# A change to a kernel

A Trainium2 kernel in raw Bass. Each change is traced through the code before it is run; then its result is given, and at the end why.

## The inputs

From the reference program:

~~~python
kernel_name = 'mk_cond_seq_d2_seqx_r2_d04e05'
~~~

The reference program's inputs, by name, type and shape:

~~~text
x: float32 [2, 2048, 512]
itok_B_34_63: int32 [2]
fside_Bx16xSxS_0: float32 [2, 16, 2048, 2048]
condB_theta: float32 [2]
condB_phi: float32 [2]
mask_Bx1xSxS_bk0: bool [2, 1, 2048, 2048]
L0_cond_W_ada: float32 [512, 1024]
L0_cond_b_ada: float32 [1024]
L0_cond_Wq: float32 [512, 512]
L0_cond_bq: float32 [512]
L0_cond_Wk: float32 [512, 512]
L0_cond_bk: float32 [512]
L0_cond_Wv: float32 [512, 512]
L0_cond_bv: float32 [512]
L0_cond_Wo: float32 [512, 512]
L0_cond_bo: float32 [512]
L0_cond_W1: float32 [512, 2048]
L0_cond_b1: float32 [2048]
L0_cond_W2: float32 [2048, 512]
L0_cond_b2: float32 [512]
L0_cond_g2: float32 [512]
L0_cond_beta2: float32 [512]
~~~

## The kernel

This version passes the check below. Parts that the changes do not touch are left out, as marked.

~~~python
import math
from contextlib import ExitStack
import numpy as np
import concourse.bass as bass
from concourse import mybir
F32 = mybir.dt.float32
F32R = mybir.dt.float32r
BF16 = mybir.dt.bfloat16
U8 = mybir.dt.uint8
I32 = mybir.dt.int32
ALU = mybir.AluOpType
ACT = mybir.ActivationFunctionType
AXIS_X = mybir.AxisListType.X
P = 128
B, S, D, F = 2, 2048, 512, 2048
H = 16
DH = D // H
DB = D // P
FB = F // P
TOK = 512
QT = TOK // P
# ... lines 22 to 26 left out
R = 2 * QT
TRIPS = B * S // (R * P) * H
# ... lines 29 to 35 left out
def chain(eng, sem, base):
    count = [0]
    def link(ins):
        count[0] += 1
        ins.then_inc(sem, 1)
        eng.wait_ge(sem, base + count[0])
    link.count = count
    return link
def phase_a(nc, sem, x, timestep, mask, theta, phi, W_ada, b_ada, Wq, bq, Wk, bk, Wv, bv, freqs,
            q_rows, k_rows, v_heads, xm_scratch, pen_scratch, ident, trig):
    with ExitStack() as ctx:
        def sb(name, shape, dt=F32):
            return ctx.enter_context(nc.sbuf_tensor(name, shape, dt))
# ... lines 49 to 71 left out
        std = sb("std", [P, QT])
        rstd = sb("rstd", [P, QT])
# ... lines 74 to 119 left out
        LN_LINKS, PART_LINKS = 4, 2 * DB
# ... lines 121 to 128 left out
        def _(pool):
            nc.gpsimd.memset(ident[:], 0.0).then_inc(const_ready, 1)
# ... lines 131 to 134 left out
        def _(sp):
            def row(v, n):
                return v.rearrange("(o n) -> o n", o=1).to_broadcast([P, n])
            sp.dma_start(freq[:], freqs.rearrange("(c p) -> p c", p=P), allow_slow_non_contiguous=True).then_inc(angles_in, 16)
            sp.dma_start(t_int[:], row(timestep, B)).then_inc(angles_in, 16)
            sp.dma_start(angle[:, 8:10], row(theta, B)).then_inc(angles_in, 16)
            sp.dma_start(angle[:, 10:12], row(phi, B)).then_inc(angles_in, 16)
            sp.dma_start(v_out[:], Wk.rearrange("(c p) n -> p c n", p=P)).then_inc(wk_in, 16)
            sp.dma_start(b_ada_all[:], row(b_ada, 2 * D)).then_inc(b_ada_in, 16)
# ... lines 144 to 147 left out
            sp.dma_start(bv_all[:], row(bv, D)).then_inc(bv_in, 16)
            sp.sem_inc(pen_stored, 16)
            for i in range(4):
                sp.sem_inc(stored[i], 16)
# ... lines 152 to 155 left out
            def tile(u):
                b, s = u // NS, u % NS
                for g in range(NG):
# ... lines 159 to 169 left out
                    if g < 2 * DB:
                        to = k_rows if g < DB else q_rows
                        parts = (part_hi, part_lo, part_lo, part_hi) if g < DB else (part_hi, part_lo, part_hi, part_lo)
# ... lines 173 to 175 left out
                    else:
                        sp.dma_start(v_heads[bass.ds(b * H, H), :, bass.ds((s * QT + i) * DH, DH)].rearrange("h p d -> p h d"),
                                     v_out[:, i, :].rearrange("p (h d) -> p h d", h=H)).then_inc(stored[i], 16)
# ... lines 179 to 187 left out
        def _(act):
            def load_x(u):
                act.dma_start(xin[:], x[bass.ds(u, 1)].rearrange("u (t p) n -> p (u t) n", p=P)).then_inc(x_in, 16)
            def load_mask(u):
                act.dma_start(mask_in[:], mask[bass.ds(u, 1)].rearrange("u (t p) n -> p (u t) n", p=P)).then_inc(mask_ld, 16)
            def permute(w, loaded):
                nc.scalar.copy(w[:].rearrange("p c (i d h) -> p (c i) d h", d=DH, h=4),
                               loaded.rearrange("p c (i h d) -> p (c i) d h", d=DH, h=4)).then_inc(by_dim_ready, 1)
            def spread(v):
                act.wait_ge(var_ready, v + 1)
                nc.scalar.activation(std[:], mean_var[:, :, 1], ACT.Sqrt, bias=eps_a[:]).then_inc(std_ready, 1)
            def copy_turned(v):
                for c in range(DB):
# ... lines 201 to 206 left out
                    nc.scalar.copy(xT[:, c, :], bankT[c][:]).then_inc(xt_ready, 1)
# ... lines 208 to 215 left out
            nc.scalar.copy(exact[:, 0, 0:P].rearrange("p (d h) -> p d h", h=4), by_dim(ident[:])).then_inc(by_dim_ready, 1)
            act.wait_ge(angles_ready, 1)
            nc.scalar.activation(trig[:], angle[:], ACT.Sin).then_inc(sines_ready, 1)
            act.wait_ge(sines_ready, 1)
            nc.scalar.activation(emb_sig[:], trig[:, 0:8], ACT.Sigmoid).then_inc(sines_ready, 1)
# ... lines 221 to 248 left out
        def _(dve):
            link = chain(dve, a_chain, 0)
# ... lines 251 to 274 left out
            nc.vector.tensor_copy(emb_wide[:], emb_act[:].rearrange("p (c o) -> p c o", o=1).to_broadcast([P, 8, P])).then_inc(emb_ready, 1)
# ... lines 276 to 278 left out
            def normalise(v, piece):
# ... lines 280 to 304 left out
                if piece == 5:
# ... lines 306 to 308 left out
                    dve.sem_inc(ln_chain, 1)
# ... lines 310 to 313 left out
            def modulation(b):
                dve.wait_ge(ada_ready, 2 * b + (1 if b == 0 else 2))
                nc.vector.scalar_tensor_tensor(out=scale1[:, b, :], in0=bankG[2 * b][:], scalar=1.0,
                                               in1=b_ada_all[:, 0:D], op0=ALU.add, op1=ALU.add).then_inc(ada_used, 1)
                dve.wait_ge(ada_ready, 2 * b + (2 if b == 0 else 3))
                nc.vector.tensor_tensor(shift[:, b, :], bankG[2 * b + 1][:], b_ada_all[:, D:2 * D], ALU.add).then_inc(ada_used, 1)
# ... lines 320 to 329 left out
            dve.sem_inc(proj_used, 4)
            dve.wait_ge(ada_used, 5)
            dve.wait_ge(bv_in, 16)
            def tile(u):
                link = chain(dve, part_chain, u * PART_LINKS)
                for g in range(NG):
# ... lines 336 to 338 left out
                    if g < 2 * DB:
                        bias, scale = (bias_col[:, 0], 1.0) if g < DB else (bias_col[:, 1], QSCALE)
                        nc.vector.tensor_scalar(exact[:, g % 2, :], bankG[i][:], bias[:, i:i + 1], scale, ALU.add, ALU.mult).then_inc(proj_used, 1)
# ... lines 342 to 344 left out
                    else:
                        nc.vector.tensor_tensor(v_out[:, i, :], bankG[i][:], bv_all[:], ALU.add).then_inc(proj_used, 1)
# ... lines 347 to 352 left out
        def _(pe):
# ... lines 354 to 391 left out
            pe.sem_inc(xt_psum, 4)
# ... lines 393 to 398 left out
                tile(u)
            tile(NU - 1)
class Programs:
    def __init__(self, sync, gpsimd, scalar, vector, tensor, left=None):
        self.sync, self.gpsimd, self.scalar, self.vector, self.tensor = sync, gpsimd, scalar, vector, tensor
# ... lines 404 to 414 stand in the diff
    CH = 2
    CW = S // CH
    N = 512
    QR = KB // 4
    PE_MASKED = 192
    POOL_MASKED = S - PE_MASKED
    GROUPS = B * S // (R * P)
    NT = TRIPS * R
    UNITS = TRIPS * 2
    assert QR * P == N
    def sb(name, shape, dt=F32):
        return ctx.enter_context(nc.sbuf_tensor(name, shape, dt))
    ring = sb("ring", [P, R, S])
    values = sb("values", [P, 2, KB, DH])
    penb = sb("penb", [P, R, S], BF16)
    probT = sb("probT", [P, 2, KB, TOK])
    low_part = sb("low_part", [P, R])
    low = sb("low", [P, R])
    ctxp = sb("ctxp", [P, TOK])
    identb = sb("identb", [P, P], BF16)
    with ExitStack() as rounded:
        keys = rounded.enter_context(nc.sbuf_tensor("keys", [P, 2, S], F32R))
        queries = rounded.enter_context(nc.sbuf_tensor("queries", [P, 2, TOK], F32R))
# ... lines 438 to 442 left out
    bias_in = [sem(f"bias_in{i}") for i in range(R)]
    pen_in = [sem(f"pen_in{i}") for i in range(R)]
# ... lines 445 to 448 left out
    masked = sem("masked")
    scored = sem("scored")
    added = sem("added")
    low_kept = sem("low_kept")
    exp_done = sem("exp_done")
    turned = sem("turned")
    out_act = sem("out_act")
    out_dve = sem("out_dve")
    pv_done = sem("pv_done")
    ctx_copied = sem("ctx_copied")
    ctx_stored = sem("ctx_stored")
    SCORED0, TURNED0, PV0 = 2 * R * CH, 4 * R, 2
    def turn_bank(t, n):
        return bankT[(0, 1, 2, 0)[n] if t % 2 == 0 else (2, 1, 0, 2)[n]]
    def sync(sp):
        def of_head(rows, b, h):
            group, member = b * DB + h // 4, h % 4
            return rows[bass.ds(group, 1)].rearrange("o (r m) n -> (o m) r n", m=4)[bass.ds(member, 1)].rearrange("o r n -> (o r) n")
        def load_head(b, pair, h, first):
            it = (b * (GROUPS // B) + pair) * H + h
            for j in range(R):
                i, hh, qt = it * R + j, j // QT, j % QT
                sp.wait_ge(turned, i * 4 + 4)
                sp.dma_start(ring[:, j, :], side[bass.ds(b * H + h, 1), bass.ds((pair * R + j) * P, P), :].rearrange("o q k -> (o q) k")).then_inc(bias_in[j], 16)
                if first:
                    sp.dma_start(penb[:, j, :], pen_scratch[bass.ds(b * NS + pair * 2 + hh, 1), :, qt * S:(qt + 1) * S].rearrange("o p n -> (o p) n")).then_inc(pen_in[j], 16)
                if j == 0:
                    sp.wait_ge(scored, it * R * CH + R * CH)
                    sp.dma_start(keys[:, bass.ds(it % 2, 1), :].rearrange("p o n -> p (o n)").bitcast(F32),
                                 of_head(k_rows, b, h)).then_inc(k_in, 16)
                if qt == 0:
                    sp.wait_ge(scored, it * R * CH + (R + QT * (1 + hh)) * CH)
                    sp.dma_start(queries[:, hh, :].bitcast(F32),
                                 of_head(q_rows, b, h)[:, bass.ds((pair * 2 + hh) * TOK, TOK)]).then_inc(q_in[hh], 16)
        with sp.Fori(0, B) as b:
            with sp.Fori(0, GROUPS // B) as pair:
                load_head(b, pair, 0, True)
                with sp.Fori(1, H) as h:
                    load_head(b, pair, h, False)
    def gpsimd(pool):
        with pool.Fori(0, GROUPS) as g:
            with pool.Fori(0, H) as h:
                for j in range(R):
                    pool.wait_ge(bias_in[j], (g * H + h) * 16 + 16)
                    pool.wait_ge(pen_in[j], g * 16 + 16)
                    nc.gpsimd.tensor_tensor(ring[:, j, 0:POOL_MASKED], ring[:, j, 0:POOL_MASKED], penb[:, j, 0:POOL_MASKED], ALU.add).then_inc(masked, 1)
    def known(v):
        return isinstance(v, int)
    def live(number, count):
        return not known(number) or 0 <= number < count
    def need(eng, s, v):
        if not known(v) or v > 0:
            eng.wait_ge(s, v)
    def trips(eng, step, after):
        for j in range(R):
            step(0, j)
# ... lines 505 to 510 stand in the diff
    def closing(it, j):
        return it * 2 - 2 if j < QT else it * 2 - 1
    def column(all_tiles, it, j):
        if known(it):
            return all_tiles[:, it, j:j + 1]
        return all_tiles[:, bass.ds(it, 1), j:j + 1].rearrange("p o n -> p (o n)")
    def vector(dve, after):
        nc.vector.tensor_copy(identb[:], ident[:]).then_inc(identb_ready, 1)
        def copy_quarter(it, j, n, lag):
            t, k = it * R + j - lag, (j - lag) % R
            hh, q = k // QT, k % QT
            if live(t, NT):
                dve.wait_ge(turned, TURNED0 + t * 4 + n + 1)
                if q == 0 and n == 2:
                    dve.wait_ge(pv_done, PV0 - 1 + (it * 2 if j == 2 else it * 2 + 1))
                nc.vector.tensor_copy(probT[:, hh, QR * n:QR * (n + 1), q * P:(q + 1) * P],
                                      turn_bank(k, n)[:].rearrange("p (c q) -> p c q", c=QR)).then_inc(out_dve, 1)
        def add(it, j, c):
            i = it * R + j
            if live(i, NT):
                dve.wait_ge(scored, SCORED0 + i * CH + c + 1)
                if c == 0:
                    dve.wait_ge(masked, i + 1)
                else:
                    dve.wait_ge(added, i * CH + c)
# ... lines 536 to 539 left out
                nc.vector.tensor_tensor_reduce(out=at, in0=scores[c][:], in1=at, scale=-1.0,
                                               scalar=low_part[:, j:j + 1] if c else -MASKED,
                                               op0=ALU.add, op1=ALU.min,
                                               accum_out=low[:, j:j + 1] if c else low_part[:, j:j + 1]).then_inc(added, 1)
# ... lines 544 to 549 left out
    def scalar(act, after):
        def load_values(it, hh):
            batch, h = it // (TRIPS // B), it % H
            act.dma_start(values[:, hh, :, :].rearrange("p k d -> p (k d)"),
                          v_heads[bass.ds(batch * H + h, 1)].rearrange("o p n -> (o p) n")).then_inc(v_in[hh], 16)
        act.sem_inc(ctx_stored, 16)
        load_values(0, 0)
        load_values(0, 1)
        def step(it, j):
            i = it * R + j
            if live(i - 1, NT):
                k, trip = (j - 1) % R, it if j else it - 1
                act.wait_ge(added, i * CH)
                if j == 0:
                    nc.scalar.copy(low_all[:, bass.ds(trip, 1), :].rearrange("p o n -> p (o n)"), low[:]).then_inc(low_kept, 1)
                nc.scalar.activation(ring[:, k, :], ring[:, k, :], ACT.Exp, bias=low[:, k:k + 1], scale=-1.0,
                                     accum_out=column(sums_all, trip, k)).then_inc(exp_done, 1)
            if live(i - 2, NT):
                k = (j - 2) % R
                hh, q = k // QT, k % QT
                for n in (0, 1):
                    act.wait_ge(turned, TURNED0 + (i - 2) * 4 + n + 1)
                    if q == 0 and n == 0:
                        act.wait_ge(pv_done, PV0 - 1 + (it * 2 if j == 2 else it * 2 + 1))
                    nc.scalar.copy(probT[:, hh, QR * n:QR * (n + 1), q * P:(q + 1) * P],
                                   turn_bank(k, n)[:].rearrange("p (c q) -> p c q", c=QR)).then_inc(out_act, 1)
            unit, hh = closing(it, j), 0 if j < QT else 1
            if j % QT == 1 and live(unit, UNITS):
                act.wait_ge(pv_done, PV0 + unit + 1)
                act.wait_ge(ctx_stored, unit * 16 + 16)
                nc.scalar.copy(ctxp[:], bank_ctx[:]).then_inc(ctx_copied, 1)
                if not known(it) or it < TRIPS:
                    load_values(it, hh)
# ... lines 583 to 589 stand in the diff
        pe.sem_inc(scored, SCORED0)
        pe.sem_inc(turned, TURNED0)
        pe.sem_inc(pv_done, PV0)
        pe.wait_ge(identb_ready, 1)
        def score(it, j, c):
            i, hh, q = it * R + j, j // QT, j % QT
            if live(i, NT):
                if j == 0 and c == 0:
                    pe.wait_ge(k_in, it * 16 + 16)
                if q == 0 and c == 0:
                    pe.wait_ge(q_in[hh], it * 16 + 16)
                need(pe, added, i * CH + c - 1)
            for n in range(CW // N):
                if n == CW // N - 1:
                    free_before_turn(it, j, c)
                if live(i, NT):
                    last = nc.tensor.matmul(scores[c][:, n * N:(n + 1) * N], queries[:, hh, q * P:(q + 1) * P],
                                            keys[:, bass.ds(it % 2, 1), c * CW + n * N:c * CW + (n + 1) * N].rearrange("p o n -> p (o n)"),
                                            start=True, stop=not (c == CH - 1 and n == CW // N - 1))
            if live(i, NT):
                if c == CH - 1:
                    pe.wait_ge(pen_in[j], (it // H) * 16 + 16)
                    last = nc.tensor.matmul(scores[c][:, CW - PE_MASKED:CW], identb[:], penb[:, j, POOL_MASKED:S],
                                            start=False, stop=True)
                last.then_inc(scored, 1)
        def free_before_turn(it, j, c):
            t = it * R + j - 2
            if live(t, NT):
                if c == 0:
                    pe.wait_ge(exp_done, t + 1)
                else:
                    need(pe, out_dve, t * 2 - 1)
        def turn(it, j, n):
# ... lines 623 to 636 left out
            if live(t, NT):
                last.then_inc(turned, 1)
# ... lines 639 to 641 left out
        def copied_before_weigh(it, j):
            n, unit, hh = weighed(it, j)
            if live(unit, UNITS):
                pe.wait_ge(out_act if n < 2 else out_dve, (unit * QT + QT - 1) * 2 + n % 2 + 1)
        def weigh(it, j):
            n, unit, hh = weighed(it, j)
            if live(unit, UNITS) and n == 0:
                pe.wait_ge(v_in[hh], it * 16 if j == 2 else it * 16 + 16)
                need(pe, ctx_copied, unit)
            for c in range(4):
                if live(unit, UNITS):
                    last = nc.tensor.matmul(bank_ctx[DH * c:DH * (c + 1), :], values[:, hh, QR * n + c, :],
                                            probT[:, hh, QR * n + c, :], start=(n == 0), stop=(n == 3))
            if live(unit, UNITS) and n == 3:
                last.then_inc(pv_done, 1)
# ... lines 657 to 659 left out
            turn(it, j, 0)
            turn(it, j, 1)
            weigh(it, j)
            turn(it, j, 2)
            turn(it, j, 3)
# ... lines 665 to 672 stand in the diff
        return ctx.enter_context(nc.sbuf_tensor(name, shape, dt))
    def f32(place):
        return place if place.dtype == F32 else place.bitcast(F32)
    def places(block, first, count):
        return f32(block[:, first:first + count, :]).rearrange("p r n -> p (r n)")
    ring, penb = left.ring, left.penb
    w1 = ring[:, 0:4, :]
    w2 = places(ring, 4, 4).rearrange("p (f n) -> p f n", n=D)
# ... lines 681 to 690 stand in the diff
    hn = early[:, 3 * DB * TOK:4 * DB * TOK].rearrange("p (t n) -> p t n", n=D)
    hT = late_half[:, 0:2 * DB * TOK].rearrange("p (a c n) -> p a c n", a=2, n=TOK)
    hidden = late_half[:, 2 * DB * TOK:3 * DB * TOK].rearrange("p (f n) -> p f n", n=TOK)
    y = late_half[:, 3 * DB * TOK:4 * DB * TOK].rearrange("p (t n) -> p t n", n=D)
    spare = f32(left.keys[:, 1, :])
    gate = spare[:, 0:2 * TOK].rearrange("p (a n) -> p a n", n=TOK)
    rot_a = spare[:, 2 * TOK:4 * TOK].rearrange("p (a n) -> p a n", n=D)
    rot_b = left.values[:].rearrange("p a k d -> p (a k d)").rearrange("p (a n) -> p a n", n=D)
    b1_col = sb("b1_col", [P, FB])
    b1_scaled = sb("b1_scaled", [P, FB])
# ... lines 701 to 708 stand in the diff
    rstd = sb("rstd_c", [P, QT])
    acc = [bank[:] for bank in left.bankT] + [left.bank_ctx[:]]
# ... lines 711 to 726 stand in the diff
    first_chain, first_var, first_std, first_hn = sem("first_chain"), sem("first_var"), sem("first_std"), sem("first_hn")
    c_chain = sem("c_chain")
    c_var, c_std = sem("c_var"), sem("c_std")
    hn_ready = sem("hn_ready")
    h_turned = sem("h_turned")
    hT_ready = sem("hT_ready")
# ... lines 733 to 737 left out
    rotated = sem("rotated")
    y_ready = sem("y_ready")
    y_stored = [sem(f"y_stored{i}") for i in range(2)]
    def need(eng, s, v):
        if not isinstance(v, int) or v > 0:
# ... lines 743 to 753 stand in the diff
            front(1, f)
        for f in range(FB + 2):
            ffn(1, f)
            front(2, f)
            late(0, f)
# ... lines 759 to 770 left out
    def sync(sp):
        def row(v):
            return v.rearrange("(o n) -> o n", o=1).to_broadcast([P, D])
        def after_scores(j):
            sp.wait_ge(left.scored, left.SCORED0 + (LAST + j + 1) * CH)
            sp.wait_ge(left.masked, LAST + j + 1)
# ... lines 777 to 785 stand in the diff
            sp.dma_start(w1[:, c, :], W1[c * P:(c + 1) * P, :]).then_inc(w1_in, 16)
        def load_w2(c):
            sp.dma_start(w2[:, 4 * c:4 * c + 4, :], W2.rearrange("(c p) n -> p c n", p=P)[:, 4 * c:4 * c + 4, :]).then_inc(w2_in, 16)
        sp.dma_start(b1_col[:], b1.rearrange("(c p) -> p c", p=P), allow_slow_non_contiguous=True).then_inc(vec_in, 16)
        sp.wait_ge(left.scored, left.SCORED0 + LAST * CH)
        sp.dma_start(wo, Wo.rearrange("(c p) n -> p c n", p=P)).then_inc(wo_in, 16)
        sp.wait_ge(left.ctx_stored, 16 + 2 * H * 16)
        after_scores(1)
        load_parts(first_parts[0], 0, 0, first_ld[0])
        after_turns(0)
# ... lines 796 to 802 stand in the diff
        load_xm(0)
        for c in (2, 3):
# ... lines 805 to 824 stand in the diff
            load(v)
    def gpsimd(pool):
        def add_parts(place, v, c):
# ... lines 828 to 836 stand in the diff
            pool.wait_ge(y_ready, u * QT + t + 1)
            pool.dma_start(out[bass.ds(u, 1), t * P:(t + 1) * P, :].rearrange("o p n -> (o p) n"),
                           rot_a[:, t % 2, :]).then_inc(y_stored[t % 2], 16)
# ... lines 840 to 855 stand in the diff
        for u in (NU - 2, NU - 1):
            for t in range(QT):
# ... lines 858 to 876 stand in the diff
        for c in range(DB):
# ... lines 878 to 885 stand in the diff
            if FB - DB <= f < FB:
                c = f - (FB - DB)
                act.wait_ge(h_turned, v * DB + c + 1)
                nc.scalar.copy(hT[:, bass.ds(v % 2, 1), c, :].rearrange("p o n -> p (o n)"), fore[c % 2]).then_inc(hT_ready, 1)
        def ffn(u, f):
            if isinstance(u, int) and u == 0 and f == 0:
                act.wait_ge(consts_ready, 1)
            if f < FB:
                act.wait_ge(up_done, u * FB + f + 1)
                act.wait_ge(hid_ready, u * FB + f + 3)
# ... lines 896 to 911 stand in the diff
                ins.then_inc(first_chain, 1)
                dve.wait_ge(first_chain, count[0])
# ... lines 914 to 939 stand in the diff
                dve.wait_ge(x2_ready, t + 1)
                dve.nop(nofuse=True)
                link(nc.vector.bn_stats(stats[:, t, :], x2[:, 0, t, :]))
                dve.nop(nofuse=True)
                nc.vector.bn_aggr(mean_var[:, t, :], stats[:, t, :]).then_inc(first_var, 1)
                dve.wait_ge(first_std, t + 1)
                link(nc.vector.reciprocal(rstd[:, t:t + 1], std[:, t:t + 1]))
                link(nc.vector.tensor_scalar(hn[:, t, :], x2[:, 0, t, :], mean_var[:, t, 0:1], rstd[:, t:t + 1], ALU.subtract, ALU.mult))
                link(nc.vector.tensor_tensor(hn[:, t, :], hn[:, t, :], g2_all, ALU.mult))
                nc.vector.tensor_tensor(hn[:, t, :], hn[:, t, :], beta2_all, ALU.add).then_inc(first_hn, 1)
            for t in range(QT):
                last = nc.vector.tensor_tensor(x2[:, 0, t, :], x2[:, 0, t, :], b2_all, ALU.add)
            link(last)
        def front(v, f):
            def link(ins, n):
# ... lines 955 to 974 stand in the diff
                nc.vector.tensor_tensor(x2_v[:, t, :], fore[t % 2], xm_in[:, t, :], ALU.add).then_inc(x2_ready, 1)
            if f == 9:
                dve.wait_ge(x2_ready, v * QT + QT)
# ... lines 978 to 999 stand in the diff
            if f == 12:
                for t in range(QT):
                    last = nc.vector.tensor_tensor(x2_v[:, t, :], x2_v[:, t, :], b2_all, ALU.add)
                link(last, LINKS)
        def ffn(u, f):
            if f < FB:
                dve.wait_ge(gate_ready, u * FB + f + 1)
                dve.wait_ge(down_done, u * FB + f + 1)
                nc.vector.scalar_tensor_tensor(out=hidden[:, f % 4, :], in0=up[f % 2], scalar=b1_col[:, f:f + 1],
                                               in1=gate[:, f % 2, :], op0=ALU.add, op1=ALU.mult).then_inc(hid_ready, 1)
            if f == FB + 1:
                dve.wait_ge(down_done, u * FB + FB + 4)
                for t in range(QT):
                    nc.vector.tensor_tensor(y[:, t, :], acc[t], of(x2, u)[:, t, :], ALU.add).then_inc(acc_read, 1)
        def late(u, t):
            if t < QT:
                dve.wait_ge(acc_read, u * QT + t + 5)
                need(dve, y_stored[t % 2], u * 32 + (t // 2) * 16)
                pairs = y[:, t, :].rearrange("p (n k e) -> p n k e", k=2, e=2)
                to_a = rot_a[:, t % 2, :].rearrange("p (n k e) -> p n k e", k=2, e=2)
                to_b = rot_b[:, t % 2, :].rearrange("p (n k e) -> p n k e", k=2, e=2)
                for k in range(2):
                    cos_k = cosines[:, bass.ds(u // NS, 1), k:k + 1].rearrange("p o n -> p (o n)")
                    sin_k = sines[:, bass.ds(u // NS, 1), k:k + 1].rearrange("p o n -> p (o n)")
                    nc.vector.tensor_scalar(to_a[:, :, k, :], pairs[:, :, k, :], cos_k, None, ALU.mult)
                    nc.vector.tensor_scalar(to_b[:, :, k, 0], pairs[:, :, k, 1], sin_k, None, ALU.mult)
# ... lines 1026 to 1045 stand in the diff
                last = nc.tensor.matmul(first_fore[t], ctxT[:, c, t * P:(t + 1) * P], wo[:, c, :], start=(c == 0), stop=(c == DB - 1))
            last.then_inc(wo_done, 1)
        def first_turn(t):
            pe.wait_ge(first_hn, t + 1)
            for c in range(DB):
                last = nc.tensor.transpose(acc[c][:, t * P:(t + 1) * P], hn[:, t, c * P:(c + 1) * P], ident[:])
# ... lines 1052 to 1069 stand in the diff
                    last = nc.tensor.matmul(fore[t % 2], ctxT[:, c, t * P:(t + 1) * P], wo[:, c, :], start=(c == 0), stop=(c == DB - 1))
                last.then_inc(wo_done, 1)
            elif FB - DB <= f < FB:
                c = f - (FB - DB)
                if c == 0:
                    pe.wait_ge(hn_ready, v)
                if c >= 2:
                    pe.wait_ge(hT_ready, v * DB + c - 1)
                for t in range(QT):
                    last = nc.tensor.transpose(fore[c % 2][:, t * P:(t + 1) * P], hn[:, t, c * P:(c + 1) * P], ident[:])
                last.then_inc(h_turned, 1)
        def ffn(u, f):
            if f == 0:
                pe.wait_ge(hT_ready, u * DB + DB)
                pe.wait_ge(w1_in, 64)
            if f < FB:
                pe.wait_ge(hid_ready, u * FB + f + 3)
                for c in range(DB):
                    last = nc.tensor.matmul(up[f % 2], w1[:, c, f * P:(f + 1) * P], hT[:, bass.ds(u % 2, 1), c, :].rearrange("p o n -> p (o n)"),
                                            start=(c == 0), stop=(c == DB - 1))
                last.then_inc(up_done, 1)
            if f >= 2:
                k = f - 2
                pe.wait_ge(hid_ready, u * FB + k + 5)
                if k == 0:
                    pe.wait_ge(w2_in, 64)
                    pe.wait_ge(acc_read, u * QT + 4)
                for t in range(QT):
# ... lines 1098 to 1107 stand in the diff
        first_wo(3)
        for t in range(1, QT):
            first_turn(t)
        supertiles(pe, ffn, front, nothing)
    return Programs(sync, gpsimd, scalar, vector, tensor, (scalar_between, vector_between, tensor_between))
def build(nc, a, out):
    q_rows = nc.dram_tensor("q_rows", (B * DB, 4 * P, S), F32, kind="Internal").ap()
    k_rows = nc.dram_tensor("k_rows", (B * DB, 4 * P, S), F32, kind="Internal").ap()
# ... lines 1116 to 1121 stand in the diff
            return ctx.enter_context(nc.semaphore(name))
        ident = ctx.enter_context(nc.sbuf_tensor("ident", [P, P], F32))
        sums_all = ctx.enter_context(nc.sbuf_tensor("sums_all", [P, TRIPS, R], F32))
        low_all = ctx.enter_context(nc.sbuf_tensor("low_all", [P, TRIPS, R], F32))
        trig = ctx.enter_context(nc.sbuf_tensor("trig", [P, 16], F32))
        phase_a(nc, sem, a["x"], a["itok_B_34_63"], a["mask_Bx1xSxS_bk0"], a["condB_theta"], a["condB_phi"],
                a["L0_cond_W_ada"], a["L0_cond_b_ada"], a["L0_cond_Wq"], a["L0_cond_bq"], a["L0_cond_Wk"], a["L0_cond_bk"],
                a["L0_cond_Wv"], a["L0_cond_bv"], a["freqs"], q_rows, k_rows, v_heads, xm_scratch, pen_scratch,
                ident, trig)
# ... lines 1131 to 1137 stand in the diff
        def _(sp):
            attention.sync(sp)
            final.sync(sp)
        @block.gpsimd
        def _(pool):
# ... lines 1143 to 1156 left out
_VECTORS = ["itok_B_34_63", "condB_theta", "condB_phi"] + ["L0_cond_" + n for n in
            ("W_ada", "b_ada", "Wq", "bq", "Wk", "bk", "Wv", "bv", "Wo", "bo", "W1", "b1", "W2", "b2", "g2", "beta2")]
def kernel(**inputs):
# ... lines 1160 to 1168 left out
    half = D // 2
# ... lines 1170 to 1175 left out
~~~

## The check

Each version is built for the chip and then run in the instruction-level simulator with its race detector on. The run must end, and the outputs must be finite and agree with the reference within bounds. A version can fail by a data race, a semaphore race, a deadlock, NaN or inf, wrong values, a read of memory that it has not written, or a refusal by the build. The simulator fills memory that was never written with NaN and refuses most reads of bytes that still belong to an earlier tile.

## Change 1, to the kernel above

~~~diff
--- before.py
+++ after.py
@@ -404,11 +404,11 @@
         self.left = left
 class Left:
     def __init__(self, ring, penb, probT, keys, queries, values, scores, bankT, bank_ctx,
-                 masked, scored, added, turned, pv_done, ctx_copied, ctx_stored, SCORED0, TURNED0, PV0):
+                 masked, scored, added, exp_done, turned, pv_done, ctx_copied, ctx_stored, SCORED0, TURNED0, PV0):
         self.ring, self.penb, self.probT = ring, penb, probT
         self.keys, self.queries, self.values = keys, queries, values
         self.scores, self.bankT, self.bank_ctx = scores, bankT, bank_ctx
-        self.masked, self.scored, self.added, self.turned = masked, scored, added, turned
+        self.masked, self.scored, self.added, self.exp_done, self.turned = masked, scored, added, exp_done, turned
         self.pv_done, self.ctx_copied, self.ctx_stored = pv_done, ctx_copied, ctx_stored
         self.SCORED0, self.TURNED0, self.PV0 = SCORED0, TURNED0, PV0
 def phase_b(nc, sem, ctx, side, q_rows, k_rows, v_heads, pen_scratch, ctx_scratch, ident, sums_all, low_all):
@@ -505,6 +505,7 @@
         with eng.Fori(1, TRIPS) as it:
             for j in range(R):
                 step(it, j)
+        after(-1)
         for j in range(R):
             step(TRIPS, j)
             after(j)
@@ -583,7 +584,7 @@
             if j % QT == 2 and live(unit, UNITS):
                 trip = it - 1
                 act.wait_ge(ctx_copied, unit + 1)
-                act.dma_start(ctx_scratch[bass.ds((trip // H) * 2 * H + hh * H + trip % H, 1)].rearrange("o p n -> (o p) n"),
+                act.dma_start(ctx_scratch[bass.ds((trip // H) * 2 * H + hh * H + trip % H, 1)].rearrange("o (d g) q -> (o g) d q", g=4),
                               ctxp[:]).then_inc(ctx_stored, 16)
         trips(act, step, after)
     def tensor(pe, after):
@@ -665,8 +666,9 @@
         trips(pe, step, after)
     return Programs(sync, gpsimd, scalar, vector, tensor,
                     Left(ring, penb, probT, keys_again, queries_again, values, scores, bankT, bank_ctx,
-                         masked, scored, added, turned, pv_done, ctx_copied, ctx_stored, SCORED0, TURNED0, PV0))
-def phase_c(nc, sem, ctx, left, ctx_scratch, xm_scratch, Wo, bo, W1, b1, W2, b2, g2, beta2, out, ident, trig, sums_all, low_all):
+                         masked, scored, added, exp_done, turned, pv_done, ctx_copied, ctx_stored, SCORED0, TURNED0, PV0))
+def phase_c(nc, sem, ctx, left, ctx_scratch, xm_scratch, Wo, bo, W1, b1, W2, b2, g2, beta2, out, ident, trig, sums_all, low_all,
+            recip_scratch):
     CH = 2
     LAST = (TRIPS - 1) * R
     def sb(name, shape, dt=F32):
@@ -681,10 +683,11 @@
     wo = f32(left.keys[:, 0, :]).rearrange("p (c n) -> p c n", n=D)
     parts = places(penb, 0, 4).rearrange("p (a k n) -> p a k n", a=2, n=TOK)
     xm_in = places(penb, 4, 2).rearrange("p (t n) -> p t n", n=D)
-    recip_wide = places(penb, 6, 1).rearrange("p (a t n) -> p a t n", a=2, n=P)
-    bo_all, b2_all = places(penb, 7, 1)[:, 0:D], places(penb, 7, 1)[:, D:2 * D]
-    g2_all, beta2_all = (f32(left.queries[:, i, :]) for i in range(2))
+    per_row = places(penb, 6, 1).rearrange("p (a n) -> p a n", n=TOK)
+    g2_all, beta2_all = places(penb, 7, 1)[:, 0:D], places(penb, 7, 1)[:, D:2 * D]
+    bo_all, b2_all = (left.queries[:, i, :] for i in range(2))
     first_parts = [parts[:, 0], parts[:, 1]] + [ring[:, i, :].rearrange("p (k n) -> p k n", n=TOK) for i in range(2)]
+    first_per_row = [per_row[:, 0], per_row[:, 1], ring[:, 4, 0:TOK], ring[:, 4, TOK:2 * TOK]]
     early, late_half = (left.probT[:, i].rearrange("p k n -> p (k n)") for i in range(2))
     ctxT = early[:, 0:DB * TOK].rearrange("p (c n) -> p c n", n=TOK)
     x2 = early[:, DB * TOK:3 * DB * TOK].rearrange("p (a t n) -> p a t n", a=2, n=D)
@@ -701,8 +704,6 @@
     eps_c = sb("eps_c", [P, 1])
     cosines = sb("cosines", [P, B, 2])
     sines = sb("sines", [P, B, 2])
-    undefined = sb("undefined", [P, H, QT])
-    recip = sb("recip", [P, H, QT])
     stats = sb("stats_c", [P, QT, 6])
     mean_var = sb("mean_var_c", [P, QT, 2])
     std = sb("std_c", [P, QT])
@@ -711,16 +712,21 @@
     fore = [left.scores[0][:, i * TOK:(i + 1) * TOK] for i in range(2)]
     up = [left.scores[1][:, i * TOK:(i + 1) * TOK] for i in range(2)]
     first_fore = fore + up
+    recip_rows, undefined = up
     vec_in = sem("vec_in")
     wo_in, w1_in, w2_in = sem("wo_in"), sem("w1_in"), sem("w2_in")
     consts_ready = sem("consts_ready")
+    bo_in = sem("bo_in")
     first_ld = [sem(f"first_ld{i}") for i in range(DB)]
+    per_row_ld = sem("per_row_ld")
     part_ld, xm_ld = [sem(f"part_ld{i}") for i in range(2)], sem("xm_ld")
     halved = sem("halved")
     summed = sem("summed")
+    recip_chain = sem("recip_chain")
     recip_ready = sem("recip_ready")
-    wide_ready = sem("wide_ready")
     recip_turned = sem("recip_turned")
+    recip_copied = sem("recip_copied")
+    recip_stored = sem("recip_stored")
     ctxT_ready = sem("ctxT_ready")
     wo_done = sem("wo_done")
     x2_ready = sem("x2_ready")
@@ -743,11 +749,10 @@
             eng.wait_ge(s, v)
     def of(buffer, u):
         return buffer[:, bass.ds(u % 2, 1)].rearrange("p o t n -> p (o t) n")
-    def in_unit(all_tiles, v):
-        by_group = all_tiles[:].rearrange("p (g h) (k t) -> p g k h t", h=H, t=QT)
-        if isinstance(v, int):
-            return by_group[:, v // 2, v % 2]
-        return by_group[:, bass.ds(v // 2, 1), bass.ds(v % 2, 1)].rearrange("p g k h t -> p (g k) h t")
+    GROUPS = TRIPS // H
+    GC = H * R
+    def of_groups(all_tiles, first, count):
+        return all_tiles[:, first * H:(first + count) * H, :].rearrange("p t r -> p (t r)")
     def supertiles(eng, ffn, front, late):
         for f in range(FB + 2):
             ffn(0, f)
@@ -777,9 +782,11 @@
         def after_turns(j):
             sp.wait_ge(left.turned, left.TURNED0 + (LAST + j + 1) * 4)
         def load_parts(to, v, c, signal):
-            for k in range(4):
-                sp.dma_start(to[DH * k:DH * (k + 1)],
-                             ctx_scratch[bass.ds(v * H + 4 * c + k, 1)].rearrange("o (g d) q -> d (o g) q", d=DH)).then_inc(signal, 16)
+            sp.dma_start(to.rearrange("p k n -> p (k n)"),
+                         ctx_scratch[bass.ds(v * H + 4 * c, 4)].rearrange("h (d g) q -> (h d) (g q)", g=4)).then_inc(signal, 16)
+        def load_per_row(to, group, half, c, signal):
+            sp.dma_start(to, recip_scratch[bass.ds(group * H + 4 * c, 4), bass.ds(half * TOK, TOK)]
+                         .rearrange("h (o n) -> h o n", o=1).to_broadcast([4, DH, TOK])).then_inc(signal, 16)
         def load_xm(v):
             sp.dma_start(xm_in, xm_scratch[bass.ds(v, 1)].rearrange("o p (t n) -> p (o t) n", n=D)).then_inc(xm_ld, 16)
         def load_w1(c):
@@ -796,7 +803,7 @@
         load_parts(first_parts[2], 0, 2, first_ld[2])
         after_scores(3)
         load_parts(first_parts[1], 0, 1, first_ld[1])
-        sp.dma_start(g2_all, row(g2)).then_inc(vec_in, 16)
+        sp.dma_start(bo_all, row(bo)).then_inc(bo_in, 16)
         after_turns(1)
         load_parts(first_parts[3], 0, 3, first_ld[3])
         after_scores(5)
@@ -805,20 +812,27 @@
             after_turns(c)
             load_w1(c)
         after_scores(7)
+        sp.dma_start(b2_all, row(b2)).then_inc(vec_in, 16)
+        sp.dma_start(g2_all, row(g2)).then_inc(vec_in, 16)
         sp.dma_start(beta2_all, row(beta2)).then_inc(vec_in, 16)
-        sp.dma_start(bo_all, row(bo)).then_inc(vec_in, 16)
-        sp.dma_start(b2_all, row(b2)).then_inc(vec_in, 16)
-        for c in range(4):
+        after_turns(4)
+        sp.wait_ge(recip_stored, 16)
+        for c in range(DB):
+            load_per_row(first_per_row[c], 0, 0, c, per_row_ld)
+        for c in range(1, 4):
             after_turns(4 + c)
             load_w2(c)
         for c in range(2):
             sp.wait_ge(ctxT_ready, 3 + c)
             load_w1(c)
+        load_w2(0)
         def load(v):
             sp.wait_ge(left.ctx_stored, 16 + (v // 2 + 1) * (2 * H * 16))
+            sp.wait_ge(recip_stored, 32)
             for c in range(DB):
                 sp.wait_ge(ctxT_ready, v * DB + c - 1)
                 load_parts(parts[:, c % 2], v, c, part_ld[c % 2])
+                load_per_row(per_row[:, c % 2], v // 2, v % 2, c, part_ld[c % 2])
             sp.wait_ge(x2_ready, v * QT)
             load_xm(v)
         with sp.Fori(1, NU) as v:
@@ -828,9 +842,13 @@
             nc.gpsimd.tensor_tensor(place[:, 0:2, :], place[:, 0:2, :], place[:, 2:4, :], ALU.add).then_inc(halved, 1)
             pool.wait_ge(halved, v * DB + c + 1)
             nc.gpsimd.tensor_tensor(place[:, 0, :], place[:, 0, :], place[:, 1, :], ALU.add).then_inc(summed, 1)
-        def parts_of(v, c):
-            pool.wait_ge(part_ld[c % 2], (v - 1) * 128 + (c // 2) * 64 + 64)
+        def context(v, c):
+            pool.wait_ge(part_ld[c % 2], (v - 1) * 64 + (c // 2) * 32 + 32)
             add_parts(parts[:, c % 2], v, c)
+            pool.wait_ge(summed, v * DB + c + 1)
+            if c == 0:
+                pool.wait_ge(wo_done, v * QT)
+            nc.gpsimd.tensor_tensor(ctxT[:, c, :], parts[:, c % 2, 0, :], per_row[:, c % 2], ALU.mult).then_inc(ctxT_ready, 1)
         def finish(u, t):
             pool.wait_ge(rotated, u * QT + t + 1)
             nc.gpsimd.tensor_tensor(rot_a[:, t % 2, :], rot_a[:, t % 2, :], rot_b[:, t % 2, :], ALU.add).then_inc(y_ready, 1)
@@ -840,16 +858,17 @@
         for c in range(DB):
             pool.wait_ge(first_ld[c], 64)
             add_parts(first_parts[c], 0, c)
+        pool.wait_ge(first_hn, QT)
         for c in range(DB):
-            parts_of(1, c)
+            context(1, c)
         def between(v):
-            parts_of(v, 0)
-            parts_of(v, 1)
+            context(v, 0)
+            context(v, 1)
             finish(v - 2, 0)
             finish(v - 2, 1)
-            parts_of(v, 2)
+            context(v, 2)
             finish(v - 2, 2)
-            parts_of(v, 3)
+            context(v, 3)
             finish(v - 2, 3)
         with pool.Fori(2, NU) as v:
             between(v)
@@ -858,19 +877,17 @@
                 finish(u, t)
         for i in range(2):
             pool.wait_ge(y_stored[i], NU * QT // 2 * 16)
-    def widen(act, v, c):
-        act.wait_ge(recip_ready, v + 1)
-        need(act, recip_turned, v * DB + c - 1)
-        nc.scalar.copy(recip_wide[:, c % 2].rearrange("p t (h d) -> p t h d", d=DH),
-                       recip[:, 4 * c:4 * c + 4, :].rearrange("p h (t o) -> p t h o", o=1).to_broadcast([P, QT, 4, DH])).then_inc(wide_ready, 1)
+    def keep_rows(act, first, count, n):
+        act.wait_ge(recip_turned, n)
+        nc.scalar.copy(of_groups(low_all, first, count), recip_rows[:, first * GC:(first + count) * GC]).then_inc(recip_copied, 1)
+        act.wait_ge(recip_copied, n)
+        act.dma_start(recip_scratch[first * H:(first + count) * H, :].rearrange("(g h) (j q) -> (h j) g q", h=H, q=P),
+                      of_groups(low_all, first, count).rearrange("p (g q) -> p g q", q=P)).then_inc(recip_stored, 16)
     def scalar_between(act, j):
         if j == 0:
-            widen(act, 0, 0)
-            widen(act, 0, 1)
-        if j == 3:
-            widen(act, 0, 2)
-            widen(act, 0, 3)
+            keep_rows(act, 0, 1, 1)
     def scalar(act):
+        keep_rows(act, 1, GROUPS - 1, 2)
         for t in range(QT):
             act.wait_ge(first_var, t + 1)
             nc.scalar.activation(std[:, t:t + 1], mean_var[:, t, 1:2], ACT.Sqrt, bias=eps_c[:]).then_inc(first_std, 1)
@@ -878,8 +895,6 @@
             act.wait_ge(h_turned, c + 1)
             nc.scalar.copy(hT[:, 0, c, :], acc[c]).then_inc(hT_ready, 1)
         def front(v, f):
-            if 1 <= f <= DB:
-                widen(act, v, f - 1)
             if f == 10:
                 act.wait_ge(c_var, v)
                 nc.scalar.activation(std[:], mean_var[:, :, 1], ACT.Sqrt, bias=eps_c[:]).then_inc(c_std, 1)
@@ -896,16 +911,19 @@
                 nc.scalar.activation(gate[:, f % 2, :], up[f % 2], ACT.Sigmoid, scale=1.702,
                                      bias=b1_scaled[:, f:f + 1]).then_inc(gate_ready, 1)
         supertiles(act, ffn, front, nothing)
-    def divisors(dve, v):
-        nc.vector.tensor_scalar(undefined[:], in_unit(low_all, v), 2.0, 0.0, ALU.mult, ALU.mult)
-        nc.vector.reciprocal(recip[:], in_unit(sums_all, v)).then_inc(c_chain, 1)
-        dve.wait_ge(c_chain, v * 7 + 1)
-        nc.vector.tensor_tensor(recip[:], recip[:], undefined[:], ALU.add).then_inc(recip_ready, 1)
+    def divisors(dve, first, count, n):
+        cols = slice(first * GC, (first + count) * GC)
+        sums = of_groups(sums_all, first, count)
+        nc.vector.tensor_scalar(undefined[:, cols], of_groups(low_all, first, count), 2.0, 0.0, ALU.mult, ALU.mult)
+        nc.vector.reciprocal(sums, sums).then_inc(recip_chain, 1)
+        dve.wait_ge(recip_chain, n)
+        nc.vector.tensor_tensor(sums, sums, undefined[:, cols], ALU.add).then_inc(recip_ready, 1)
     def vector_between(dve, j):
-        if j == 0:
-            divisors(dve, 0)
+        if j == -1:
+            dve.wait_ge(left.added, TRIPS * R * CH)
+            divisors(dve, 0, 1, 1)
     def vector(dve):
-        LINKS = 7
+        LINKS = 6
         def first_front():
             def link(ins):
                 count[0] += 1
@@ -914,26 +932,25 @@
             count = [0]
             def context(c):
                 dve.wait_ge(summed, c + 1)
-                dve.wait_ge(recip_turned, c + 1)
-                nc.vector.tensor_tensor(ctxT[:, c, :], first_fore[c], first_parts[c][:, 0, :], ALU.mult).then_inc(ctxT_ready, 1)
+                nc.vector.tensor_tensor(ctxT[:, c, :], first_parts[c][:, 0, :], first_per_row[c], ALU.mult).then_inc(ctxT_ready, 1)
             nc.vector.memset(eps_c[:], EPS)
             for b in range(B):
                 for k in range(2):
                     nc.vector.tensor_copy(sines[:, b, k:k + 1], trig[:, 8 + 2 * k + b:9 + 2 * k + b])
                     nc.vector.tensor_copy(cosines[:, b, k:k + 1], trig[:, 12 + 2 * k + b:13 + 2 * k + b])
-            dve.wait_ge(left.pv_done, left.PV0 + 2 * TRIPS - 1)
-            context(0)
-            context(1)
-            dve.wait_ge(vec_in, 80)
-            nc.vector.tensor_scalar(b1_scaled[:], b1_col[:], 1.702, None, ALU.mult).then_inc(consts_ready, 1)
+            dve.wait_ge(left.exp_done, TRIPS * R)
+            divisors(dve, 1, GROUPS - 1, 2)
+            dve.wait_ge(bo_in, 16)
             dve.wait_ge(xm_ld, 16)
-            for t in range(2):
-                nc.vector.tensor_tensor(xm_in[:, t, :], xm_in[:, t, :], bo_all, ALU.add)
-            context(2)
-            context(3)
-            for t in range(2, QT):
+            for t in range(QT):
                 last = nc.vector.tensor_tensor(xm_in[:, t, :], xm_in[:, t, :], bo_all, ALU.add)
             link(last)
+            dve.wait_ge(left.pv_done, left.PV0 + 2 * TRIPS - 1)
+            dve.wait_ge(per_row_ld, DB * 16)
+            for c in range(DB):
+                context(c)
+            dve.wait_ge(vec_in, 64)
+            nc.vector.tensor_scalar(b1_scaled[:], b1_col[:], 1.702, None, ALU.mult).then_inc(consts_ready, 1)
             for t in range(QT):
                 dve.wait_ge(wo_done, t + 1)
                 nc.vector.tensor_tensor(x2[:, 0, t, :], first_fore[t], xm_in[:, t, :], ALU.add).then_inc(x2_ready, 1)
@@ -955,20 +972,11 @@
                 ins.then_inc(c_chain, 1)
                 dve.wait_ge(c_chain, v * LINKS + n)
             x2_v = of(x2, v)
-            if f == 0:
-                need(dve, wide_ready, v * DB)
-                divisors(dve, v)
-                need(dve, wo_done, v * QT)
-            if 1 <= f <= DB:
-                c = f - 1
-                dve.wait_ge(summed, v * DB + c + 1)
-                dve.wait_ge(recip_turned, v * DB + c + 1)
-                nc.vector.tensor_tensor(ctxT[:, c, :], fore[c % 2], parts[:, c % 2, 0, :], ALU.mult).then_inc(ctxT_ready, 1)
             if f == 4:
                 dve.wait_ge(xm_ld, v * 16 + 16)
                 for t in range(QT):
                     last = nc.vector.tensor_tensor(xm_in[:, t, :], xm_in[:, t, :], bo_all, ALU.add)
-                link(last, 2)
+                link(last, 1)
             if 5 <= f < 9:
                 t = f - 5
                 dve.wait_ge(wo_done, v * QT + t + 1)
@@ -978,22 +986,22 @@
                 dve.nop(nofuse=True)
                 for t in range(QT):
                     last = nc.vector.bn_stats(stats[:, t, :], x2_v[:, t, :])
-                link(last, 3)
+                link(last, 2)
                 dve.nop(nofuse=True)
                 for t in range(QT):
                     last = nc.vector.bn_aggr(mean_var[:, t, :], stats[:, t, :])
                 last.then_inc(c_var, 1)
             if f == 10:
                 dve.wait_ge(c_std, v)
-                link(nc.vector.reciprocal(rstd[:], std[:]), 4)
+                link(nc.vector.reciprocal(rstd[:], std[:]), 3)
                 need(dve, h_turned, v * DB)
                 for t in range(QT):
                     last = nc.vector.tensor_scalar(hn[:, t, :], x2_v[:, t, :], mean_var[:, t, 0:1], rstd[:, t:t + 1], ALU.subtract, ALU.mult)
-                link(last, 5)
+                link(last, 4)
             if f == 11:
                 for t in range(QT):
                     last = nc.vector.tensor_tensor(hn[:, t, :], hn[:, t, :], g2_all, ALU.mult)
-                link(last, 6)
+                link(last, 5)
                 for t in range(QT):
                     last = nc.vector.tensor_tensor(hn[:, t, :], hn[:, t, :], beta2_all, ALU.add)
                 last.then_inc(hn_ready, 1)
@@ -1026,20 +1034,18 @@
                     last = nc.vector.tensor_scalar(to_b[:, :, k, 1], pairs[:, :, k, 0], sin_k, -1.0, ALU.mult, ALU.mult)
                 last.then_inc(rotated, 1)
         first_front()
-        dve.sem_inc(c_chain, LINKS - 1)
+        dve.sem_inc(c_chain, LINKS)
         dve.sem_inc(hid_ready, 4)
         dve.sem_inc(acc_read, 4)
         supertiles(dve, ffn, front, late)
-    def turn_recip(pe, v, c, bank):
-        for t in range(QT):
-            last = nc.tensor.transpose(bank[:, t * P:(t + 1) * P], recip_wide[:, c % 2, t, :], ident[:])
+    def turn_recip(pe, first, count, n):
+        pe.wait_ge(recip_ready, n)
+        for g in range(first, first + count):
+            last = nc.tensor.transpose(recip_rows[:, g * GC:(g + 1) * GC], of_groups(sums_all, g, 1), ident[:])
         last.then_inc(recip_turned, 1)
     def tensor_between(pe, j):
-        if j in (2, 4):
-            pe.wait_ge(left.added, TRIPS * R * CH)
-            for c in (j - 2, j - 1):
-                pe.wait_ge(wide_ready, c + 1)
-                turn_recip(pe, 0, c, first_fore[c])
+        if j == 0:
+            turn_recip(pe, 0, 1, 1)
     def tensor(pe):
         def first_wo(t):
             for c in range(DB):
@@ -1052,18 +1058,11 @@
                 if t == QT - 1:
                     last.then_inc(h_turned, 1)
         def front(v, f):
-            if 1 <= f <= DB:
-                c = f - 1
-                pe.wait_ge(wide_ready, v * DB + c + 1)
-                if c < 2:
-                    need(pe, hT_ready, v * DB - 1 + c)
-                else:
-                    pe.wait_ge(ctxT_ready, v * DB + c - 1)
-                turn_recip(pe, v, c, fore[c % 2])
-            elif 5 <= f < 9:
+            if 5 <= f < 9:
                 t = f - 5
                 if t < 2:
                     pe.wait_ge(ctxT_ready, v * DB + DB)
+                    pe.wait_ge(hT_ready, v * DB - 1 + t)
                 else:
                     pe.wait_ge(x2_ready, v * QT + t - 1)
                 for c in range(DB):
@@ -1098,10 +1097,12 @@
                     last = nc.tensor.matmul(acc[t], hidden[:, k % 4, t * P:(t + 1) * P], w2[:, k, :], start=(k == 0), stop=(k == FB - 1))
                 last.then_inc(down_done, 1)
         pe.sem_inc(down_done, 4)
+        turn_recip(pe, 1, GROUPS - 1, 2)
         pe.wait_ge(wo_in, 16)
         pe.wait_ge(ctxT_ready, DB)
         first_wo(0)
         first_wo(1)
+        pe.wait_ge(recip_copied, 2)
         first_wo(2)
         pe.wait_ge(left.ctx_copied, 2 * TRIPS)
         first_turn(0)
@@ -1116,6 +1117,7 @@
     v_heads = nc.dram_tensor("v_heads", (B * H, P, KB * DH), F32, kind="Internal").ap()
     xm_scratch = nc.dram_tensor("xm_scratch", (NU, P, QT * D), F32, kind="Internal").ap()
     pen_scratch = nc.dram_tensor("pen_scratch", (NU, P, QT * S), BF16, kind="Internal").ap()
+    recip_scratch = nc.dram_tensor("recip_scratch", (TRIPS, R * P), F32, kind="Internal").ap()
     ctx_scratch = nc.dram_tensor("ctx_scratch", (NU * H, P, TOK), F32, kind="Internal").ap()
     with ExitStack() as ctx:
         def sem(name):
@@ -1131,7 +1133,7 @@
         attention = phase_b(nc, sem, ctx, a["fside_Bx16xSxS_0"], q_rows, k_rows, v_heads, pen_scratch, ctx_scratch, ident, sums_all, low_all)
         final = phase_c(nc, sem, ctx, attention.left, ctx_scratch, xm_scratch, a["L0_cond_Wo"], a["L0_cond_bo"], a["L0_cond_W1"],
                         a["L0_cond_b1"], a["L0_cond_W2"], a["L0_cond_b2"], a["L0_cond_g2"], a["L0_cond_beta2"], out, ident, trig,
-                        sums_all, low_all)
+                        sums_all, low_all, recip_scratch)
         scalar_between, vector_between, tensor_between = final.left
         block = ctx.enter_context(nc.Block())
         @block.sync
~~~

### Trace

1. Inventory of the hunks.
 - `Left` also carries `exp_done`; `trips` calls `after(-1)` before the tail steps.
 - The `ctx_scratch` store keeps its bytes count but writes through `"o (d g) q -> (o g) d q"`, a permutation of rows.
 - `phase_c` gains `recip_scratch`. `recip_wide` is replaced by `per_row` in penb row 6; g2/beta2 move to penb row 7; bo/b2 move to `queries`. `first_per_row` also uses ring row 4.
 - SBUF `undefined` and `recip` go; `recip_rows, undefined = up` are the two banks of `scores[1]`.
 - New semaphores: `bo_in`, `per_row_ld`, `recip_chain`, `recip_copied`, `recip_stored`; `wide_ready` goes.
 - `load_parts` becomes one DMA instead of four; `load_per_row` is new; the order of constant loads and of w2 changes.
 - Pool: `parts_of` becomes `context` with new counts and the ctxT multiply. ACT: `widen` becomes `keep_rows`. DVE: `divisors` by groups, chain length 6. PE: `turn_recip` by groups.
 - `build` allocates `recip_scratch` [64, 1024].

2. Shapes. TRIPS = 4096/1024·16 = 64, R = 8, GROUPS = 4, GC = 16·8 = 128. `recip_rows[:, g*GC:(g+1)*GC]` covers 4·128 = 512 fp32 columns, exactly one 2 KiB bank. A group of `sums_all` is [128, 16·8] = [128, 128], a legal transpose with `ident`. `recip_scratch` row h, columns j·128+q, matches partition h·8+j: (h j) has strides 1024 and 128, which merge. Sizes agree.

3. Row permutation of the context. ctxp partition p = 4d+g goes to DRAM row g·32+d. The load views `"h (d g) q -> (h d) (g q)"` with g=4: partition (h,d) takes rows 4d..4d+3. Formerly the rows were (g d) with d inner, `"o (g d) q -> d (o g) q"`; bank_ctx partition was DH·c + d for c in 0..3. The new store sends source partition s = 32c+d, in order, to (g, d) with g=c, and so to row d·4+c. The first sentence of this step had the direction reversed; the destination view is indexed (g, d) and its memory row is 4d+g. The load then reads part g at free block g. Values agree.

4. Divisors in the tail. DVE at `after(-1)` waits `left.added` at 64·8·2 = 1024, reached by its own adds up to trip 63, then writes `undefined` columns 0..127 in `up[1]`. The last reader of scores[1] was the DVE's add and the last writer a scored matmul, so that bank is free. Group 0 holds trips 0..15, whose sums were written long before. Can the second PE `turn_recip` write `up[0]` while ACT still copies group 0 from it? ACT's `keep_rows(act, 0, 1, 1)` precedes its later `out_act` copies, and PE waits `out_act` in `copied_before_weigh` for the last unit; the Trainium skill's PSUM page says the ScalarE queue is strict FIFO, so this pair is ordered by that chain.

5. Bank reuse later: `first_wo(2)` writes `up[0]` after `recip_copied` 2; `first_wo(3)` writes `up[1]` after ctxT_ready 4, which follows the DVE reads of `undefined`. Closed.

6. SBUF places. penb rows 6 and 7 are loaded after `after_scores(7)`, which waits both scored and masked. ring row 4 waits `after_turns(4)`. queries half 0 is overwritten after `after_scores(3)`, where its last score is counted; half 1 after `after_scores(7)`.

7. Semaphore counts for the steady trips. For v = 1, each c issues one parts DMA and one per-row DMA on `part_ld[c % 2]`: 32 per c, 64 per trip per parity. Pool waits `(v - 1) * 64 + (c // 2) * 32 + 32`: 32, 32, 64, 64 for v=1, and 64+32 for v=2. These agree with the new loader. vec_in: b1, b2, g2, beta2 = 64, matching `dve.wait_ge(vec_in, 64)`; bo_in 16 matches.

8. The same count for the first supertile. Does Pool's wait still match `first_ld`? The sync program calls `load_parts(first_parts[c], 0, c, first_ld[c])` once for each c = 0, 2, 1, 3. The old body looped `for k in range(4)` with `.then_inc(signal, 16)`, giving 64. The new body has a single `sp.dma_start(...).then_inc(signal, 16)`, giving 16. The first per-row loads go to `per_row_ld`, not to `first_ld`: 4·16 = 64 there, which matches `dve.wait_ge(per_row_ld, DB * 16)`. The Pool hunk keeps, as unchanged context:
 `pool.wait_ge(first_ld[c], 64)`
 followed by `add_parts(first_parts[c], 0, c)`. `first_ld[0]` ends at 16 and never reaches 64. No printed line adds to it, and `load(v)` loads its parts on `part_ld`. The DMA page of the Trainium skill has one DMA raise its semaphore by the full increment it names, here 16, whichever number of engines it uses.

9. Consequence. Pool stops at c = 0, so `summed` stays 0. DVE `context(0)` waits `summed` at 1 and stops; `ctxT_ready` stays 0; PE stops at `pe.wait_ge(ctxT_ready, DB)`; ACT stops at `first_var`; sync stops at `ctxT_ready` 3 before `load_w1`. Every engine is blocked for ever, on every schedule.

10. Something that could come earlier: `load_per_row` gives a source [4, 32, 512] for a destination [128, 512], and the context store a destination [4, 32, 512] for ctxp [128, 512]. Element counts agree (65536), and the partition side keeps its dim 0; whether the builder compares shapes is not shown. Removed waits on `wide_ready` guarded only removed buffers. The front's fore banks now wait `hT_ready` v·4−1+t, the count of the preceding supertile's copies, so no race is found before the stall.

11. Forecast: the wait of 64 against a total of 16 on `first_ld[c]` is certain on every schedule and is met when the attention phase hands over. A shape refusal is only possible. The run is expected to hang.

Verdict before the run: it deadlocks (chance of passing: 3 in 100).

### Result

The version failed with a semaphore race.

~~~text
SemaphoreRace: Activation (I-2150) increments semaphore 190:recip_stored from 16 to 32 and is not ordered after SP (I-1503)'s wait for it >= 16, which can be met by Activation (I-2132) (incremented it to 16) and also by this update: on hardware the wait may pass after either.
~~~

## Trying a fix

The message concerns `recip_stored`, not the wait that steps 8 and 9 name. ACT's group 0 store from `keep_rows(act, 0, 1, 1)` takes it from 0 to 16 (I-2132); the store of groups 1 to 3 takes it to 32 (I-2150). SP's `sp.wait_ge(recip_stored, 16)` (I-1503) counts one store, yet ACT waits neither for that wait nor for its first DMA before issuing the second, and DMA completions have no queue order. Change 1's two calls set this off. The second increment must follow the first: ACT itself can wait for 16, which needs no new semaphore and no signal from SP. Steps 8 and 9 remain right about a second fault: `first_ld[c]` gets 16 from the single `load_parts` DMA while Pool waits for 64. That wait must become 16.

~~~diff
--- before.py
+++ after.py
@@ -857,5 +857,5 @@
                            rot_a[:, t % 2, :]).then_inc(y_stored[t % 2], 16)
         for c in range(DB):
-            pool.wait_ge(first_ld[c], 64)
+            pool.wait_ge(first_ld[c], 16)
             add_parts(first_parts[c], 0, c)
         pool.wait_ge(first_hn, QT)
@@ -888,4 +888,5 @@
             keep_rows(act, 0, 1, 1)
     def scalar(act):
+        act.wait_ge(recip_stored, 16)
         keep_rows(act, 1, GROUPS - 1, 2)
         for t in range(QT):
~~~

ACT's second store now follows the increment that SP's wait counts, and the first store depends on nothing later, so the new wait adds no cycle. Pool's four waits equal the one DMA on each `first_ld[c]`. The counts of `part_ld`, `per_row_ld`, `vec_in` and `c_chain` agree on recount. The risk lies past the former stall: a data race over reused penb, ring or PSUM places, or a wrong order of rows, which no run has yet reached. Chance of passing: 80 in 100.

The patched version passed the check.

The run confirms that the pair of edits passes; it does not test either edit alone, and the patched version was not run on a chip. The patch cures both faults and keeps the change. It gives up one overlap: Activation's wait stands in front of all of `keep_rows(act, 1, GROUPS - 1, 2)`, so that copy too starts after the first store has landed. Just before the second store would suffice.

## Why change 1 failed

A wait for at least a count is safe from an increment that it does not count if that increment is ordered after the wait, or after the increments that the wait counted. The Activation queue gives neither order between two stores' completions. Before the change the reciprocals stayed on the chip, so there was no such store and no such wait.

A chip could be harmed (not run): the DMA page of the Trainium skill says that the engines of a DMA finish independently, and that two DMAs in flight on one semaphore can fill the count before the first has landed. Group 0's loads could then read stale `recip_scratch`. It needs the first store still in flight while parts of the second complete, which no wait excluded.

The second rule: a wait's count must not exceed what can be added to its semaphore without the wait having passed. Four DMAs per `first_ld[c]` had supplied the 64.

The trace in hindsight. Steps 7 and 8 recounted `part_ld`, `vec_in`, `bo_in`, `per_row_ld` and `first_ld`, but no step counted `recip_stored`, which step 1 listed as new. Putting `sp.wait_ge(recip_stored, 16)` beside the two calls of `keep_rows` shows two sources for one partial threshold, with no order between them.

The second fault, in step 8, is real in the code, and the patched version mends it. The stall itself was not run to.

Step 10 ended with no race found before the stall, which was false, and step 11's forecast of a hang came second to it. The stalled Pool does not block the path to the race: `divisors(dve, 1, GROUPS - 1, 2)` precedes `context(c)`, the second `turn_recip` precedes `pe.wait_ge(ctxT_ready, DB)`, and the second `keep_rows` precedes the wait for `first_var`. Both stores are therefore issued despite the stall. Step 3's first mapping, from partition 4d+g to row g·32+d, was reversed; the step then corrected it to partition 32g+d and row 4d+g.

To carry over. When a change adds a semaphore that two DMAs increment and another engine waits for at less than the total, check that the second DMA is ordered after that wait or after the first DMA's completion. When a certain hang is found, check which flagged accesses the other engines still reach before they stall.
